# A change to a kernel

A Trainium2 kernel in Tile. Each change is traced through the code before it is run; then its result is given, and at the end why.

## The inputs

From the reference program:

~~~python
kernel_name = 'mk_adj_preln_d2_adj_512_122af1'
def setup_inputs(seed: int = 0):
    np.random.seed(seed)
    _w = jnp.asarray
    def _rec_inputs():
        import jax
        import jax.numpy as jnp
        _gk = jax.random.key(seed)
        x = -0.0002928 + 1 * jax.random.normal(jax.random.fold_in(_gk, 1), (3327, 512), jnp.float32)
        _a = jax.random.bernoulli(jax.random.fold_in(_gk, 2), 0.00480914, (3327, 3327))
        _a = jnp.logical_or(_a, jnp.swapaxes(_a, -1, -2))
        _a = jnp.logical_or(_a, jnp.eye(3327, dtype=bool))
        _af = _a.astype(jnp.float32)
        _af = _af * jax.random.uniform(jax.random.fold_in(_gk, 3), (3327, 3327), jnp.float32, 0.05, 5.41998)
        adj = _af
        return x, adj
    x, adj = _rec_inputs()
    def _L0_gnn_setup():
        import jax, jax.numpy as jnp
        import numpy as np
        N = 8192
        D = 512
        key = jax.random.key(seed)
        ks = jax.random.split(key, 6)
        s = 1.0 / np.sqrt(D)
        return {'x': jax.random.normal(ks[0], (N, D), jnp.float32), 'spatial_encoding': jax.random.normal(ks[1], (N, N), jnp.float32), 'edge_encoding': jax.random.normal(ks[2], (N, N), jnp.float32), 'Wq': jax.random.normal(ks[3], (D, D), jnp.float32) * s, 'bq': jnp.zeros((D,), jnp.float32), 'Wk': jax.random.normal(ks[4], (D, D), jnp.float32) * s, 'bk': jnp.zeros((D,), jnp.float32), 'Wv': jax.random.normal(ks[5], (D, D), jnp.float32) * s, 'bv': jnp.zeros((D,), jnp.float32)}
    _L0_gnn_all = _L0_gnn_setup()
    _L0_gnn_in = {k: v for k, v in _L0_gnn_all.items() if k in ('Wq', 'bq', 'Wk', 'bk', 'Wv', 'bv', )}
    del _L0_gnn_all
    def _L1_gnn_setup():
        import jax, jax.numpy as jnp
        import numpy as np
        N = 4096
        D_IN = 512
        D_OUT = 512
        key = jax.random.key(seed)
        k1, k2, k3 = jax.random.split(key, 3)
        X = jax.random.normal(k1, (N, D_IN), dtype=jnp.float32)
        A = jax.random.uniform(k2, (N, N), dtype=jnp.float32)
        W = jax.random.normal(k3, (D_OUT, D_IN), dtype=jnp.float32) * (1.0 / np.sqrt(D_IN))
        return {'X': X, 'A': A, 'W': W}
    _L1_gnn_all = _L1_gnn_setup()
    _L1_gnn_in = {k: v for k, v in _L1_gnn_all.items() if k in ('W', )}
    del _L1_gnn_all
    return {
        "x": x,
        "adj": adj,
        "L0_gnn_Wq": _L0_gnn_in["Wq"],
        "L0_gnn_bq": _L0_gnn_in["bq"],
        "L0_gnn_Wk": _L0_gnn_in["Wk"],
        "L0_gnn_bk": _L0_gnn_in["bk"],
        "L0_gnn_Wv": _L0_gnn_in["Wv"],
        "L0_gnn_bv": _L0_gnn_in["bv"],
        "L1_gnn_W": _L1_gnn_in["W"],
    }
~~~

## The kernel

This version passes the check below. Parts that the changes do not touch are left out, as marked.

~~~python
import itertools
import math
from contextlib import ExitStack, contextmanager
import concourse.bass as bass
import concourse.tile as tile
from concourse import mybir
from concourse.masks import make_identity
from concourse._compat import with_exitstack
F32 = mybir.dt.float32
AF = mybir.ActivationFunctionType
ALU = mybir.AluOpType
AX = mybir.AxisListType
P = 128
# ... lines 14 to 17 left out
ORDER = ("p5", "p1", "p6", "p7", "p2", "p3", "p4")
B_OF = {"p1": "B11", "p2": "B21", "p3": "B22", "p4": "T4", "p5": "T1", "p6": "T2", "p7": "T3"}
A_OF = {"p1": "A11", "p2": "A12", "p3": "S4", "p4": "A22", "p5": "S1", "p6": "S2", "p7": "S3"}
SUMS = ("S3", "S1", "S2", "S4")
HALF = 13
# ... lines 23 to 25 left out
H = tuple(n * P for n in HT)
Q = tuple(n * P // 2 for n in HT)
@with_exitstack
def graph_layers_kernel(
# ... lines 30 to 33 left out
    wq: bass.AP,
    wk: bass.AP,
    wvT: bass.AP,
    bq: bass.AP,
# ... lines 38 to 41 left out
):
    nc = tc.nc
    N = out.shape[0]
    NP, D = x.shape
    DC = D // P
    NT = NP // P
    scale = 1.0 / math.sqrt(D)
    E = D // 2
# ... lines 50 to 52 left out
    def store(dst, src, n):
        for a, z in pieces(n):
            nc.gpsimd.dma_start(dst[a:z], src[a:z])
    arena = ctx.enter_context(tc.tile_pool(name="arena", bufs=1))
    banks = ctx.enter_context(tc.tile_pool(name="banks", bufs=1, space=bass.MemoryType.PSUM))
    def large(k, shape, name):
        return arena.tile(shape, F32, name=name, tag=f"large{k}")
    def mid(k, shape, name):
        return arena.tile(shape, F32, name=name, tag=f"mid{k}")
    def half(k, shape, name):
        return arena.tile(shape, F32, name=name, tag=f"half{k}")
    def bank(k, name):
        return banks.tile([P, BW], F32, name=name, tag=f"bank{k}")
    def ring(*slots):
        turn = itertools.cycle(slots)
        def take(shape, name):
            kind, k = next(turn)
# ... lines 70 to 72 left out
    def in_order(*engines):
        traced = nc.cur_bb.bb.instructions
        before = traced[-1]
        yield
        begin = next(k for k in reversed(range(len(traced))) if traced[k] is before) + 1
# ... lines 78 to 83 left out
                                      reason="in_order")
                last[ins.engine] = ins
    const = ctx.enter_context(tc.tile_pool(name="const", bufs=1))
    dram = ctx.enter_context(tc.tile_pool(name="dram", bufs=1, space=bass.MemoryType.DRAM))
    small = ctx.enter_context(tc.tile_pool(name="small", bufs=4))
    ident = const.tile([P, P], F32, name="ident")
    make_identity(nc, ident)
    mhalf = const.tile([P, 1], F32, name="mhalf")
    nc.vector.memset(mhalf, -0.5)
    ones = const.tile([P, 1], F32, name="ones")
    nc.vector.memset(ones, 1.0)
    pad = const.tile([P, 1], F32, name="pad")
    nc.vector.memset(pad, 0.0)
    if N < NP:
        nc.gpsimd.affine_select(pad, pad, pattern=[[0, 1]], compare_op=ALU.is_gt, fill=-1000.0,
                                base=N - (NT - 1) * P, channel_multiplier=-1)
# ... lines 100 to 106 stand in the diff
    pd = [[dram.tile([P, len(E_AT), H[s]], F32, name=f"p{s}_{t}") for t in range(HALF)] for s in range(2)]
    sumd = [[dram.tile([P, len(SUMS), H[s]], F32, name=f"sum{s}_{t}") for t in range(HALF)] for s in range(2)]
    totd = dram.tile([1, NP], F32, name="totd")
    xbd = [dram.tile([P, D], F32, name=f"xb{i}") for i in range(NT)]
    x1d = [dram.tile([P, D], F32, name=f"x1d{i}") for i in range(NT)]
    rowd = [[dram.tile([P, D], F32, name=f"row{g}_{i}") for i in range(NT)] for g in range(3)]
    t2d = [[dram.tile([P, 4, P], F32, name=f"t2{g}_{t}") for t in range(PAIRS + 1)] for g in range(3)]
    def four_sums(o, g):
        yield nc.vector.tensor_add(o[:, 0:2], g[:, 0:4:3], g[:, 1:2].to_broadcast([P, 2, g.shape[-1]]))
        yield nc.vector.tensor_add(o[:, 2], o[:, 1], g[:, 0])
        yield nc.vector.tensor_add(o[:, 3], o[:, 2], g[:, 2])
    def four_differences(b):
        yield nc.vector.tensor_sub(b[4], b[0], b[1])
        yield nc.vector.tensor_add(b[5], b[3], b[4])
        yield nc.vector.tensor_sub(b[6], b[1], b[3])
        yield nc.vector.tensor_sub(b[7], b[2], b[5])
    def diagonal(a, r0, c0):
        lo, hi = max(r0, c0), min(r0 + P, c0 + a.shape[-1])
        return (slice(lo - c0, hi - c0), ident[:, lo - r0 : hi - r0]) if lo < hi else None
    def norm(src):
        st = small.tile([P, 6], F32, name="st")
        nc.vector.bn_stats(st, src)
        mv = small.tile([P, 2], F32, name="mv")
        nc.vector.bn_aggr(mv, st)
        ve = small.tile([P, 1], F32, name="ve")
        nc.vector.tensor_scalar(ve, mv[:, 1:2], EPS, None, op0=ALU.add)
        rstd = small.tile([P, 1], F32, name="rstd")
        nc.gpsimd.tensor_tensor(rstd, ve, mhalf, op=ALU.pow)
        def bias():
            nb = small.tile([P, 1], F32, name="nb")
            nc.vector.scalar_tensor_tensor(nb, mv[:, 0:1], -1.0, rstd, op0=ALU.mult, op1=ALU.mult)
            return nb
        return rstd, bias
    PACKS = ((0, 4), (4, 3), (7, 3), (10, 3))
    TURN = (1, 2, 0, 3)
    A = {"m1": 0, "p2": 1, "p4": 2, "p5": 3, "p6": 4, "p7": 5, "p3": 6}
    B = {"m1": 0, "p2": 2, "p3": 3, "p5": 4, "p6": 5, "p7": 6, "p4": 7}
    hp = [large(k, [P, 7, 2, n * P], f"hp{k}") for k, (_, n) in enumerate(PACKS)]
    def h_of(t, product, c):
        k = next(k for k, (a, n) in enumerate(PACKS) if a <= t < a + n)
        o = (t - PACKS[k][0]) * P
        return hp[k][:, A[product], c, o : o + P]
    def psum_ring(*ks):
        turn = itertools.cycle(ks)
        return lambda name: bank(next(turn), name)
    x_bank, y_bank, z_bank, tp_bank = psum_ring(0, 1), psum_ring(2, 3), psum_ring(4, 5), psum_ring(6, 7)
    class Chain:
        before = None
        def __init__(self, product, first, more, last):
            X, Y, Z = x_bank("X"), y_bank("Y"), z_bank("Z")
            product(Y, "m1", True)
            first(0, Y, -1)
            product(Z, "p5", True)
            first(3, Z, -1)
            product(X, "p2", True)
            more(0, X)
            product(Y, "p6", False)
            first(1, Y, -1)
# ... lines 165 to 167 left out
            product(Y, "p7", False)
            more(3, Y)
            def rest():
                product(Y, "p4", False)
                first(2, Y, 1)
                last()
            Chain.before = rest
        @staticmethod
        def finish():
            if Chain.before:
                Chain.before()
            Chain.before = None
    x_ring = ring(*((mid, k) for k in range(10, 15)), (half, 13), (half, 14))
    n_ring = ring(*((mid, k) for k in range(4)))
    def load_x(i, queue=nc.sync):
        xt = x_ring([P, D], "xt")
# ... lines 184 to 200 stand in the diff
            nc.tensor.matmul(ps[r], w_q[c // 2][:, c % 2, r * P : (r + 1) * P], w_k[c // 2][:, c % 2],
                             start=c == 0, stop=c == DC - 1)
# ... lines 203 to 214 stand in the diff
    def h_transposed(k):
        a, n = PACKS[k]
        for _, i in (o for o in order if o[0] == k):
            xt = first.pop(i) if i in first else load_x(i)
            rstd, bias = norm(xt)
            ht = n_ring([P, D], "ht")
            nc.scalar.activation(ht, xt, AF.Relu, bias=bias(), scale=rstd)
            nc.gpsimd.dma_start(rowd[0][i], ht)
            pt = tp_bank("tp").rearrange("p (c e) -> p c e", c=DC)
            for c in range(DC):
                nc.tensor.transpose(pt[:, c], ht[:, c * P : (c + 1) * P], ident)
            w = slice((i % HALF - a) * P, (i % HALF - a + 1) * P)
            if i < HALF:
                nc.scalar.copy(hp[k][:, 0:2, :, w], pt.rearrange("p (a c) e -> p a c e", a=2))
            else:
                nc.scalar.copy(hp[k][:, 2, :, w], pt[:, 2:4])
                nc.vector.tensor_add(hp[k][:, 3, :, w], hp[k][:, 2, :, w], pt[:, 0:2])
                nc.vector.tensor_add(hp[k][:, 5, :, w], hp[k][:, 0, :, w], pt[:, 0:2])
            nc.vector.tensor_add(xt, xt, bv_sb)
            nc.gpsimd.dma_start(xbd[i], xt)
        nc.vector.tensor_add(hp[k][:, 4], hp[k][:, 3], hp[k][:, 0])
        nc.vector.tensor_add(hp[k][:, 6], hp[k][:, 1], hp[k][:, 4])
    def project_q(k):
# ... lines 238 to 240 left out
        def chain(o):
            def product(ps, name, start):
                for c in range(2):
                    nc.tensor.matmul(ps[:, :w], M[B[name]][:, c, o * P : (o + 1) * P], hp[k][:, A[name], c],
                                     start=start and c == 0, stop=c == 1, skip_group_check=True)
            def first(j, ps, sign):
                d = 2 * (j % 2) + o
                nc.scalar.activation(qs[j][:, o, :w], ps[:, :w], AF.Identity, bias=u[:, d : d + 1], scale=float(sign))
            def more(j, ps):
                nc.vector.tensor_add(qs[j][:, o, :w], qs[j][:, o, :w], ps[:, :w])
            def last():
                if o == 1:
                    for j in range(4):
                        y, z = divmod(j, 2)
                        i = (y * HALF + a) * P
                        nc.gpsimd.dma_start(qd[:, 2 * z : 2 * z + 2, i : i + w], qs[j][:, :, :w])
            Chain(product, first, more, last)
# ... lines 258 to 263 stand in the diff
        project_q(k)
    groups = [(1, 0), (0, 0), (0, 1), (1, 1)]
    g_rings = ring(*((mid, k) for k in range(4))), ring(*((mid, k) for k in range(4, 8)))
    o_ring = ring((mid, 8), (mid, 9))
    e_ring = ring((mid, 10), (mid, 11))
    acc_ring = ring((mid, 13), (mid, 14))
    q_slots = ((0, 14, 1, 2, 3, 4, 5, 6), (7, 14, 8, 9, 10, 11, 12, 13))
    def queries(n):
        s, q = groups[n]
        wd = Q[s]
        qt = [half(k, [P, 2, Q[0]], "qt")[:, :, :wd] for k in q_slots[n % 2][:4]]
        for k in range(2):
            for y in range(2):
                c = STRIPS[s] * P + y * H[s] + q * wd
                nc.sync.dma_start(qt[2 * k + y], qd[:, 2 * k : 2 * k + 2, c : c + wd])
        return qt
    def more_queries(n, qt):
        wd = Q[groups[n][0]]
        qt += [half(k, [P, 2, Q[0]], "qt")[:, :, :wd] for k in q_slots[n % 2][4:]]
        for _ in four_differences(qt):
            yield
        nc.scalar.mul(qt[0], qt[0], -1.0)
        yield
    def adjacency(s, q, t):
        wd, c = Q[s], q * Q[s]
        g = [take([P, 2, Q[0]], f"g{k}")[:, :, :wd] for k, take in enumerate(g_rings)]
        for k in range(2):
            r0, c0 = (k * HALF + t) * P, STRIPS[s] * P
            src = adjT[r0 : r0 + P, c0 : c0 + 2 * H[s]].rearrange("p (y w) -> p y w", y=2)
            nc.sync.dma_start(g[k], src[:, :, c : c + wd])
        return g
    class Pair:
# ... lines 296 to 300 left out
        def to(self, dst):
            return dst[self.s][self.t][:, :, self.c : self.c + self.wd]
        def sum_of_adjacency(self, m):
# ... lines 304 to 313 left out
            if m == 1:
                nc.gpsimd.dma_start(self.to(sumd)[:, 0:2], self.o)
        def multiply(self, qt):
# ... lines 317 to 322 left out
            def first(n, ps, sign):
                nc.vector.scalar_tensor_tensor(a[n], a[n], 2.0, ps[:, :wd], op0=ALU.mult,
                                               op1=ALU.add if sign > 0 else ALU.subtract)
                if n == 2:
                    nc.scalar.activation(g[1], g[1], AF.Exp, **({"bias": pad} if self.t == HALF - 1 else {}))
                    nc.gpsimd.dma_start(self.to(pd)[:, 0:2], g[1])
                beside[{0: 0, 3: 1, 1: 3, 2: 4}[n]]()
            def more(n, ps):
# ... lines 331 to 333 left out
                beside[{0: 2, 1: 5, 3: 6}[n]]()
            Chain(product, first, more, lambda: None)
# ... lines 336 to 338 left out
        def s1(self):
            s1 = self.g[0][:, 1]
            nc.vector.tensor_add(s1, s1, self.g[1][:, 1])
            nc.gpsimd.dma_start(self.to(pd)[:, 2:4], self.g[0])
        def s2(self):
            nc.vector.tensor_add(self.e[:, 1], self.g[0][:, 0], self.g[0][:, 1])
            nc.gpsimd.dma_start(self.to(pd)[:, 4:6], self.e)
        def s4(self):
            self.last = fours[:, self.t % 2, : self.wd]
            nc.vector.tensor_add(self.last, self.e[:, 1], self.g[1][:, 0])
            nc.gpsimd.dma_start(self.to(pd)[:, 6], self.last)
# ... lines 350 to 357 left out
        def total(self, m, own=None):
            if self.t < HALF - 1:
                return
            acc, ps = Pair.acc, own or tp_bank("tot")
# ... lines 362 to 370 left out
    fours = mid(12, [P, 2, Q[0]], "s4")
# ... lines 372 to 375 left out
    def beside_of(k):
        def on(j, what, *args):
            if 0 <= j < len(steps):
                getattr(pairs[j], what)(*args)
        def difference():
            if k < len(steps) and steps[k][1] >= 6:
                next(more_of, None)
# ... lines 383 to 391 left out
    coming = queries(0)
    for _ in more_queries(0, coming):
        pass
# ... lines 395 to 399 left out
    with in_order(*(e.engine for e in (nc.vector, nc.tensor, nc.gpsimd, nc.sync))):
        for k, (n, t) in enumerate(steps):
            if t == 0:
                qt = coming
            fetch(k + 2)
            if t == 2 and n + 1 < len(groups):
                coming = queries(n + 1)
                more_of = more_queries(n + 1, coming)
            beside = beside_of(k)
            pairs[k].multiply(qt)
        k = len(steps)
        beside = beside_of(k)
        for what in beside[:2]:
            what()
        Chain.finish()
        for what in (*beside[5:], *beside_of(k + 1)[:2]):
            what()
    def totals():
        for m in range(2):
            pairs[len(steps_of_scores) - 1].total(m, bank(ROLE["p8"], "tot"))
        nc.sync.dma_start(tot, totd[0].rearrange("(i p) -> p i", p=P))
    steps_of_scores = steps
    ROLE = {"p1": 0, "p6": 2, "p7": 4, "p5": 6, "p2": 7, "p3": 1, "p4": 5, "p8": 3}
    def seven():
        return {r: bank(ROLE[r], r) for r in ("p1", "p6", "p7", "p5", "p2", "p3", "p4")}
    verdict = []
    def judge():
        if N < NP:
            other = small.tile([P, 1], F32, name="other")
            nc.vector.tensor_sub(other, tot[:, NT - 2 : NT - 1], tot[:, NT - 1 :])
            nc.vector.scalar_tensor_tensor(tot[:, NT - 1 :], other, padding, tot[:, NT - 1 :], op0=ALU.mult, op1=ALU.add)
# ... lines 431 to 433 left out
        nc.vector.scalar_tensor_tensor(good, tot, LARGE, within, op0=ALU.is_le, op1=ALU.mult)
# ... lines 435 to 437 left out
        ps = bank(ROLE["p8"], "p8")
# ... lines 439 to 441 left out
        verdict.append(ps)
    def judged():
        ps, one = verdict[0], small.tile([1, 4], F32, name="one")
        nc.vector.reduce_sum(one[:, 0:1], ps[:1, :NT], axis=AX.X)
        nc.vector.tensor_reduce(one[:, 1:2], ps[:1, P : 2 * P], axis=AX.X, op=ALU.max)
        nc.vector.tensor_reduce(one[:, 2:3], ps[:1, 2 * P : 3 * P], axis=AX.X, op=ALU.min)
        nc.vector.scalar_tensor_tensor(one[:, 3:4], one[:, 2:3], RATIO, one[:, 1:2], op0=ALU.mult, op1=ALU.is_ge)
        nc.vector.scalar_tensor_tensor(one[:, 3:4], one[:, 0:1], NT * P - 0.5, one[:, 3:4], op0=ALU.is_ge, op1=ALU.mult)
        nc.vector.tensor_scalar(bad, one[:, 3:4], 0.5, None, op0=ALU.is_lt)
    sd = const.tile([P, NT], F32, name="sd")
    rs = const.tile([P, NT], F32, name="rs")
    nsd = const.tile([P, NT], F32, name="nsd")
    nrs = const.tile([P, NT], F32, name="nrs")
    W = []
    def weights(src):
# ... lines 457 to 459 left out
        for z in range(2):
            for y in range(2):
                block = src[z * E : (z + 1) * E, y * E : (y + 1) * E]
                nc.sync.dma_start(W[2 * z + y], block.rearrange("(c p) e -> p c e", p=P))
        differences.append(four_differences(W))
    differences = []
    def difference():
        next(differences[-1])
    def turn_sign():
        nc.scalar.mul(W[0], W[0], -1.0)
# ... lines 470 to 477 left out
    def prepared():
        nc.vector.reciprocal(rs, tot)
        nc.vector.tensor_scalar(nrs, rs, -1.0, None, op0=ALU.mult)
        nc.vector.tensor_scalar(dg, dg, 1.0, None, op0=ALU.add)
        nc.gpsimd.tensor_tensor(sd, dg, mh, op=ALU.pow)
        nc.scalar.mul(nsd, sd, -1.0)
    parts = {}
    def view(k, j):
        if k not in parts:
            n = PACKS[k][1]
            parts[k] = large(k, [P, n, 4, Q[0]], f"part{k}")
        return parts[k][:, j]
    def turns(*views):
        turn = itertools.cycle(views)
        return lambda: view(*next(turn))
# ... lines 493 to 497 left out
    def set_up():
        free = [view(k, j)[:, 2 * m : 2 * m + 2] for k, j in ((2, 2), (3, 0), (3, 1), (3, 2)) for m in range(2)]
        free = [f.rearrange("p a w -> p (a w)") for f in free] + [mid(k, [P, H[0]], f"ct{k}") for k in range(10)]
        for s in range(2):
            cts[s] = [[free.pop()[:, : H[s]] for d in range(DC)] for y in range(2)]
        cts["to"] = [free.pop() for k in range(2)]
    spare = [(mid, k) for k in range(10, 15)]
# ... lines 505 to 508 left out
    xr_last = ring(*((half, k) for k in (4, 5, 6, 7)), (mid, 10), (mid, 11))
    out_last = ring((half, 12), (half, 13), *spare[2:], (half, 14))
    def left(g, s, what, t):
        js = [HALF - 1] if t is None else [t, t + PAIRS]
        a = a_ring().rearrange("p a w -> p (a w)")[:, : len(js) * H[s]].rearrange("p (k w) -> p k w", k=len(js))
        for k, j in enumerate(js):
            if g == 0:
                nc.sync.dma_start(a[:, k], pd[s][j][:, E_AT[what], :])
                continue
            if what in SUMS:
                nc.sync.dma_start(a[:, k], sumd[s][j][:, SUMS.index(what), :])
                continue
            y, z = int(what[1]) - 1, int(what[2]) - 1
# ... lines 522 to 527 left out
    class Right:
        def __init__(self, g, r, t):
            self.g, self.r = g, r
            self.its = (HALF - 1,) if t is None else (t, t + PAIRS)
            self.n = len(self.its)
            self.t2 = t2d[g][PAIRS if t is None else t]
        def rows(self, dst, h, z):
            for k, i in enumerate(self.its):
                src = rowd[self.g][h * HALF + i]
                nc.sync.dma_start(dst[:, k], src if z is None else src[:, z * E : (z + 1) * E])
        def load(self):
            n, r = self.n, self.r
            self.b = b_ring([P, 8, P], "b")
            self.own = self.b[:, 0 : 2 * n].rearrange("p (k z) e -> p k (z e)", k=n)
            if r in ("p5", "p6"):
                self.two = r_ring([P, 2, D], "rows")[:, :n]
                self.rows(self.two, 0, None)
            if r in ("p7", "p4"):
                self.one = r_ring([P, 2, E], "rows")[:, :n]
                if r == "p7":
                    self.rows(self.one, 1, 1)
                else:
                    nc.sync.dma_start(self.one, self.t2[:, 0 : 2 * n].rearrange("p (k z) e -> p k (z e)", k=n))
            if r != "p5":
                self.rows(self.own, *{"p1": (0, 0), "p6": (1, 1), "p7": (0, 1), "p2": (1, 0), "p3": (1, 1), "p4": (1, 0)}[r])
# ... lines 553 to 568 stand in the diff
        def load(self):
            self.a = left(self.g, self.s, A_OF[self.r], self.t)
        def sums(self):
            if self.t is None:
                return
            self.o = o_ring3()[:, :, : Q[self.s]]
            yield from four_sums(self.o, self.a.rearrange("p k y w -> p (k y) w"))
        def multiply(self, ps):
            a, b, w = self.a, self.right.b, Q[self.s]
            if self.t is None:
                for k, (y, z) in enumerate(((0, 0), (0, 1), (1, 0), (1, 1))):
                    yield nc.tensor.matmul(ps[("p2", "p3", "p4", "p8")[k]][:, :w], b[:, z], a[:, 0, y],
                                           start=k == 3, stop=True)
                return
            o = self.o
            for r, i, m in (
                ("p1", 0, a[:, 0, 0]), ("p6", 5, o[:, 2]), ("p7", 6, o[:, 0]), ("p5", 4, o[:, 1]),
                ("p2", 2, a[:, 1, 0]), ("p3", 3, o[:, 3]), ("p4", 7, a[:, 1, 1]),
            ):
                yield nc.tensor.matmul(ps[r][:, :w], b[:, i], m, start=self.t == 0,
                                       stop=self.t == PAIRS - 1 and r in ("p1", "p5", "p6", "p7"))
    def gather(ct, r, s, ps):
# ... lines 591 to 593 left out
        place = {"p5": (1, 1), "p1": (0, 0)}.get(r)
        if place:
            to = region(*place)
        else:
            to = [cts["to"][k][:, :hw] for k in range(2)]
        p = {k: v[:, :qw] for k, v in ps.items()}
        lo, hi = slice(0, qw), slice(qw, hw)
        r11, r12, r21, r22 = region(0, 0), region(0, 1), region(1, 0), region(1, 1)
        def settle(w):
            for k in range(2):
                if r == "p6":
                    nc.vector.tensor_sub(r12[k][:, w], to[k][:, w], r11[k][:, w])
                elif r == "p7":
                    nc.vector.tensor_add(r21[k][:, w], to[k][:, w], r12[k][:, w])
                    nc.vector.tensor_sub(r12[k][:, w], r22[k][:, w], r12[k][:, w])
                    nc.vector.tensor_sub(r22[k][:, w], r21[k][:, w], r22[k][:, w])
                elif not place:
                    into = {"p2": r11, "p3": r12, "p4": r21}[r]
                    nc.vector.tensor_add(into[k][:, w], into[k][:, w], to[k][:, w])
        c11, c12, c21, c22 = to[0][:, lo], to[1][:, lo], to[0][:, hi], to[1][:, hi]
        nc.scalar.copy(c11, p["p1"])
        nc.vector.tensor_sub(c22, p["p6"], c11)
        nc.vector.tensor_add(c21, c22, p["p7"])
        nc.vector.tensor_sub(c12, c22, p["p5"])
        nc.vector.tensor_sub(c22, c21, p["p5"])
        nc.vector.tensor_add(c11, c11, p["p2"])
        nc.vector.tensor_sub(c12, p["p3"], c12)
        if r == "p4" and s == 1:
            settle(lo)
        nc.vector.tensor_add(c21, c21, p["p4"])
        nc.vector.tensor_add(c22, c22, p["p8"])
        return lambda: settle(hi if r == "p4" and s == 1 else slice(0, hw))
# ... lines 626 to 628 left out
    class Job:
        def __init__(self, k, s, j):
            self.k, self.s, self.j = k, s, j
        def load(self):
            s, j, w = self.s, self.j, H[self.s]
            self.a, self.b = (job_ring([P, H[0]], "job")[:, :w] for _ in range(2))
            r0, c0 = (self.k * HALF + j) * P, STRIPS[s] * P
            nc.sync.dma_start(self.a, sumd[s][j][:, 1 + self.k])
            nc.sync.dma_start(self.b, adjT[r0 : r0 + P, c0 : c0 + w])
            self.d = diagonal(self.b, r0, c0)
        def make(self):
            nc.vector.tensor_add(self.a, self.a, self.b)
            if self.d:
                nc.vector.tensor_add(self.a[:, self.d[0]], self.a[:, self.d[0]], self.d[1])
            nc.gpsimd.dma_start(sumd[self.s][self.j][:, 2 + self.k], self.a)
    PARTS = (("p2", 1, True, 0, 1), ("m1", 0, True, 0, -1), ("p5", 1, False, 3, -1), ("p6", 0, False, 1, -1),
             ("p3", 1, False, 1, 1), ("p7", 0, False, 3, 1), ("p4", 0, False, 2, 1))
    class Weighted:
        def __init__(self, *its):
            self.its = its
        def sums(self):
            a11, a12, a21, a22 = self.blocks = [
                [cts[s][y][2 * z + c][:, k * P : (k + 1) * P] for c in range(2)]
                for s, y, k in map(where, self.its) for z in range(2)
            ]
# ... lines 654 to 660 stand in the diff
            name, k, new, _, _ = PARTS[j]
            left = {"m1": 0, "p2": 1, "p4": 3}.get(name)
            for c in range(2):
# ... lines 664 to 703 stand in the diff
    xrs = {}
    def finish_load(i, z=(0, 1), spot=None):
        c0, c1 = z[0] * E, (z[-1] + 1) * E
        xrs[i] = (xr_ring if spot is None else xr_last)([P, D], "xr")
        nc.scalar.dma_start(xrs[i][:, c0:c1], x1d[i][:, c0:c1])
    def finish(i, z=(0, 1), spot=None):
        s, y, k = where(i)
        n = min(P, N - i * P)
        c0, c1 = z[0] * E, (z[-1] + 1) * E
        xr = xrs[i]
        pt = bank(ROLE["p8"] if spot is None else spot, "pt")
        for d in range(c0 // P, c1 // P):
            nc.tensor.transpose(pt[:, d * P : (d + 1) * P], cts[s][y][d][:, k * P : (k + 1) * P], ident)
        o = (out_ring if spot is None else out_last)([P, D], "r")
        nc.scalar.activation(o[:, c0:c1], pt[:, c0:c1], AF.Relu, scale=sd[:, i : i + 1])
        nc.vector.tensor_add(o[:, c0:c1], o[:, c0:c1], xr[:, c0:c1])
# ... lines 720 to 726 left out
    def at(k, what, *args):
        between.setdefault(k, []).append((what, args))
    early = []
    for g in range(3):
        for n, r in enumerate(ORDER):
            for t, e in enumerate(every):
                k = number_of(g, n, 0, t)
                rh = rights[g, r, e]
                lead, make = (3, 2) if g and n == 0 else (5, 3)
                for what, when in ((rh.load, k - lead), (rh.make, k - make)):
                    if when < 0:
                        early.append(what)
                    else:
                        at(when, what)
    jobs = [Job(k, s, j) for k in range(2) for s in range(2) for j in range(HALF)]
    k0, k1 = number_of(0, 0, 1, 0), number_of(1, 5, 0, 0) - 4
    for n, job in enumerate(jobs):
# ... lines 744 to 761 stand in the diff
            (0, 6, 0, 1): (4, 5), (0, 6, 0, 3): (6, 14), (0, 6, 0, 5): (15, 16),
            (0, 6, 1, 2): (7, 8), (0, 6, 1, 3): (9, 10), (0, 6, 1, 5): (11, 12),
            (1, 0, 0, 2): (13, 19), (1, 0, 0, 4): (20, 21),
            (1, 0, 1, 1): (22, 23), (1, 0, 1, 3): (24, 25), (1, 0, 1, 5): (17, 18),
        }.items():
            pair(g, number_of(g + n, r, s, t), *its)
    for t, i in {2: 0, 3: 1, 4: 2, 5: 3}.items():
        rows(number_of(2, 5, 1, t), i)
    for t, i in enumerate((4, 5, 6, 14, 15, 16)):
        rows(number_of(2, 6, 0, t), i)
    for t, its in {1: (7,), 2: (8, 9), 3: (10,), 4: (11, 12), 5: (13,)}.items():
        for i in its:
            rows(number_of(2, 6, 1, t), i)
    for t, i in enumerate((17, 18, 19)):
        rows(number_of(2, 6, 1, t), i)
    for t, i in enumerate(range(20, NT)):
        rows(number_of(2, 4, 0, t), i, (1,))
    for k, what in ((1, totals), (2, prepare), (6, prepared), (8, judge), (9, judged)):
        at(k, what)
    at(number_of(1, 1, 0, 4), weights, w1T)
    for k in (number_of(0, 1, 0, 0), number_of(1, 2, 0, 0)):
        for n in range(4):
            at(k + n, difference)
        at(k + 4, turn_sign)
# ... lines 786 to 796 stand in the diff
            steps[k + 3].load()
        if step.t == 0:
            banks_of.update(seven())
        if not cts:
            set_up()
        if step.t is None:
            banks_of["p8"] = bank(ROLE["p8"], "p8")
        w = weighted.get(k)
        sums = steps[k + 2].sums() if k + 2 < len(steps) else iter(())
        others = between.get(k, ())
        if w is None:
            for _ in step.multiply(banks_of):
                pass
            rest = gather(cts[step.s], step.r, step.s, banks_of) if step.t is None else None
            for _ in sums:
# ... lines 812 to 833 stand in the diff
        for k in range(last):
            run(k)
    for k in range(last, len(steps)):
        run(k)
    for i in range(20, NT):
        finish_load(i, (0,), True)
    for n, i in enumerate(range(20, NT)):
        finish(i, (0,), (0, 2, 4, 6, 7, 1)[n])
@with_exitstack
def general_kernel(
    ctx: ExitStack,
    tc: tile.TileContext,
    x: bass.AP,
    adj: bass.AP,
    adjT: bass.AP,
    wq: bass.AP,
    wk: bass.AP,
    wvT: bass.AP,
    bq: bass.AP,
# ... lines 853 to 855 left out
):
    nc = tc.nc
    N, D = x.shape
    DC = D // P
    NT = (N + P - 1) // P
    NB = (N + BW - 1) // BW
    TB = BW // P
    scale = 1.0 / math.sqrt(D)
# ... lines 864 to 872 left out
    def load(dst, src, n):
        for a, z in pieces(n):
            nc.sync.dma_start(dst[a:z], src[a:z])
    def store(dst, src, n):
        for a, z in pieces(n):
            nc.gpsimd.dma_start(dst[a:z], src[a:z])
    const = ctx.enter_context(tc.tile_pool(name="const", bufs=1))
    held = ctx.enter_context(tc.tile_pool(name="held", bufs=1))
    work = ctx.enter_context(tc.tile_pool(name="work", bufs=2))
    psum = ctx.enter_context(tc.tile_pool(name="psum", bufs=2, space=bass.MemoryType.PSUM))
    dram = ctx.enter_context(tc.tile_pool(name="dram", bufs=1, space=bass.MemoryType.DRAM))
# ... lines 884 to 887 left out
    bq_sb = const.tile([P, DC], F32, name="bq_sb")
    nc.sync.dma_start(bq_sb, bq)
# ... lines 890 to 895 left out
    def layernorm(dst, src, n):
        st = work.tile([P, 6], F32, name="st")
        nc.vector.bn_stats(st[:n], src)
# ... lines 899 to 901 left out
        nc.vector.tensor_scalar(ve[:n], mv[:n, 1:2], EPS, None, op0=ALU.add)
        rstd = work.tile([P, 1], F32, name="rstd")
        nc.gpsimd.tensor_tensor(rstd[:n], ve[:n], mhalf[:n], op=ALU.pow)
        nc.vector.tensor_scalar(dst, src, mv[:n, 0:1], rstd[:n], op0=ALU.subtract, op1=ALU.mult)
    with tc.tile_pool(name="kv", bufs=1) as kv:
        hT = [kv.tile([P, DC, width(b)], F32, name=f"hT{b}") for b in range(NB)]
        v = [kv.tile([P, D], F32, name=f"v{i}") for i in range(NT)]
        with tc.tile_pool(name="proj", bufs=1) as proj:
            def load_x(i):
                xt = proj.tile([P, D], F32, name="xt", bufs=4)
                load(xt, x[i * P : i * P + rows(i)], rows(i))
                return xt
            first = [load_x(i) for i in tiles_of(0)]
            w = {}
            def weight(nm, src, tag):
                w[nm] = proj.tile([P, DC, D], F32, name=f"w{nm}", tag=tag)
                nc.sync.dma_start(w[nm], src.rearrange("(c p) o -> p c o", p=P))
            weight("q", wq, "wqv")
            weight("k", wk, "wk")
# ... lines 921 to 924 left out
            def merged():
# ... lines 926 to 931 left out
                for r in range(DC):
                    ps = psum.tile([P, D], F32, name="mm", bufs=4)
                    for c in range(DC):
                        nc.tensor.matmul(ps[:, :1], w["k"][:, c, r * P : (r + 1) * P], bq_sb[:, c : c + 1],
                                         start=c == 0, stop=c == DC - 1)
                    nc.vector.tensor_copy(u[:, r : r + 1], ps[:, :1])
            def h_transposed(b):
                for i in tiles_of(b):
                    n, t = rows(i), i % TB
                    xt = first[i] if b == 0 else load_x(i)
                    layernorm(xt[:n], xt[:n], n)
                    pt = psum.tile([P, DC, P], F32, name="tp")
                    for c in range(DC):
                        nc.tensor.transpose(pt[:, c, :n], xt[:n, c * P : (c + 1) * P], ident[:n, :n])
                    nc.scalar.activation(hT[b][:, :, t * P : t * P + n], pt[:, :, :n], AF.Relu)
            def project(b):
                wd = width(b)
                for o in range(DC):
# ... lines 950 to 953 left out
                    nc.vector.tensor_scalar(qh[b][:, o, :wd], ps[:, :wd], u[:, o : o + 1], scale / 2,
                                            op0=ALU.add, op1=ALU.mult)
# ... lines 956 to 971 left out
        S = {}
        def scores(i):
# ... lines 974 to 977 left out
            for c in range(NB):
                wd = width(c)
                s = sp.tile([P, BW], F32, name="s")
                load(s[:n, :wd], adj[i * P : i * P + n, c * BW : c * BW + wd], n)
                ch.append(s)
            xt = work.tile([P, D], F32, name="xr")
            load(xt[:n], x[i * P : i * P + n], n)
            for c in range(NB):
# ... lines 986 to 990 left out
                nc.vector.tensor_tensor_reduce(ch[c][:n, :wd], ch[c][:n, :wd], ps[:n, :wd], 2.0, LOWEST,
                                               op0=ALU.add, op1=ALU.max, accum_out=mx[:n, c : c + 1])
            nmx = work.tile([P, 1], F32, name="nmx")
            nc.vector.tensor_reduce(nmx[:n], mx[:n], axis=AX.X, op=ALU.max, negate=True)
            sums = work.tile([P, NB], F32, name="sums")
            for c in range(NB):
                wd = width(c)
                nc.scalar.activation(ch[c][:n, :wd], ch[c][:n, :wd], AF.Exp, bias=nmx[:n],
                                     accum_out=sums[:n, c : c + 1])
            tot = work.tile([P, 1], F32, name="tot")
            nc.vector.reduce_sum(tot[:n], sums[:n], axis=AX.X)
            rs = work.tile([P, 1], F32, name="rs")
            nc.vector.reciprocal(rs[:n], tot[:n])
            S[i] = ch, xt, rs
# ... lines 1005 to 1018 left out
        def attend(i):
            n = rows(i)
            _, xt, rs = S[i]
# ... lines 1022 to 1030 left out
            nc.vector.scalar_tensor_tensor(xt[:n], ps[:n], rs[:n], xt[:n], op0=ALU.mult, op1=ALU.add)
            store(x1d[i], xt[:n], n)
            y = work.tile([P, D], F32, name="y", bufs=1)
            layernorm(y[:n], xt[:n], n)
# ... lines 1035 to 1042 left out
    with tc.tile_pool(name="conv", bufs=1) as conv:
# ... lines 1044 to 1047 left out
        sd = [conv.tile([P, 1], F32, name=f"sd{i}") for i in range(NT)]
        def chunk(j, b, diagonal):
            m, wd = rows(j), width(b)
            a = conv.tile([P, BW], F32, name="a", bufs=12)
            load(a[:m, :wd], adjT[j * P : j * P + m, b * BW : b * BW + wd], m)
            if j // TB == b:
# ... lines 1054 to 1056 left out
                if diagonal:
                    junk = conv.tile([P, P], F32, name="junk", bufs=2)
                    nc.vector.scalar_tensor_tensor(junk[:m, :m], blk, 1.0, ident[:m, :m], op0=ALU.mult,
                                                   op1=ALU.mult, accum_out=dg[j][:m])
                    nc.gpsimd.tensor_tensor(sd[j][:m], dg[j][:m], mhalf[:m], op=ALU.pow)
            return a
        def temp(b, axt):
            for i in tiles_of(b):
# ... lines 1065 to 1069 left out
                nc.vector.tensor_scalar(ts[i][:n], ps[:n], sd[i][:n], None, op0=ALU.mult)
        waiting = None
        for b in range(NB):
            wd = width(b)
            acc = [psum.tile([P, BW], F32, name="mm", bufs=4) for _ in range(DC)]
# ... lines 1075 to 1087 left out
        for b in range(NB):
            its = tiles_of(b)
            acc = [psum.tile([P, D], F32, name="mm", bufs=4) for _ in its]
            res = []
            for i in its:
                xr = conv.tile([P, D], F32, name="x1", bufs=8)
                load(xr, x1d[i], rows(i))
                res.append(xr)
            for j in range(NT):
                m = rows(j)
                a = chunk(j, b, False)
                for t, i in enumerate(its):
# ... lines 1100 to 1105 left out
            for t, i in enumerate(its):
                n = rows(i)
                r = conv.tile([P, D], F32, name="r", bufs=4)
                nc.scalar.activation(r[:n], acc[t][:n], AF.Relu, scale=sd[i][:n])
                nc.vector.tensor_add(r[:n], r[:n], res[t][:n])
                store(out[i * P : i * P + n], r[:n], n)
def kernel(x, adj, L0_gnn_Wq, L0_gnn_bq, L0_gnn_Wk, L0_gnn_bk, L0_gnn_Wv, L0_gnn_bv, L1_gnn_W):
    import numpy as np
    import concourse.bacc as bacc
    from concourse.bass_utils import run_bass_kernel_spmd
# ... lines 1116 to 1127 left out
    ins = {
# ... lines 1129 to 1131 left out
        "wq": plain(L0_gnn_Wq),
        "wk": plain(L0_gnn_Wk),
        "wvT": turned(L0_gnn_Wv),
        "bq": columns(L0_gnn_bq),
# ... lines 1136 to 1139 left out
    args, arrays = [], {}
    for name, a in ins.items():
        arrays[f"in_{name}_dram"] = a
        args.append(nc.dram_tensor(f"in_{name}_dram", a.shape, mybir.dt.from_np(a.dtype), kind="ExternalInput").ap())
    out = nc.dram_tensor("out_dram", x.shape, F32, kind="ExternalOutput").ap()
    with tile.TileContext(nc) as tc:
        with tc.tile_pool(name="flag", bufs=1) as flag:
            bad = flag.tile([1, 1], mybir.dt.int32, name="bad")
            x_in, adj_in, *rest = args
# ... lines 1149 to 1153 left out
~~~

## The check

Each version is built for the chip and then run in the instruction-level simulator with its race detector on. The run must end, and the outputs must be finite and agree with the reference within bounds. A version can fail by a data race, a semaphore race, a deadlock, NaN or inf, wrong values, a read of memory that it has not written, or a refusal by the build. The simulator fills memory that was never written with NaN and refuses most reads of bytes that still belong to an earlier tile. Tile gives a tile its slot at its first write; tiles of one tag take their slots in the order in which the code first writes them, while other ready work may be reordered; a deadlock over slots is found when the kernel is built.

## Change 1, to the kernel above

~~~diff
--- before.py
+++ after.py
@@ -100,7 +100,6 @@
     padding = const.tile([P, 1], F32, name="padding")
     nc.vector.tensor_scalar(padding, pad, -1e-3, None, op0=ALU.mult)
     bq_sb = const.tile([P, DC], F32, name="bq_sb")
-    nc.sync.dma_start(bq_sb, bq)
     tot = const.tile([P, NT], F32, name="tot")
     E_AT = {"A12": 0, "A22": 1, "A11": 2, "S1": 3, "S3": 4, "S2": 5, "S4": 6}
     qd = dram.tile([P, DC, NP], F32, name="qd")
@@ -184,17 +183,26 @@
         queue.dma_start(xt, x[i * P : (i + 1) * P])
         return xt
     order = [(k, t + y * HALF) for k in TURN for t in range(PACKS[k][0], sum(PACKS[k])) for y in range(2)]
-    first = {i: load_x(i, nc.scalar) for _, i in order[:6]}
     def blocks(slots, name):
         return [b[:, k] for b in (half(j, [P, 2, 2, E], name) for j in slots) for k in range(2)]
     w_q, w_k = ([half(k, [P, 2, D], name) for k in slots] for name, slots in (("wq", (0, 1)), ("wk", (2, 3))))
+    first = {}
     for c in range(DC):
-        for w, src in ((w_q, wq), (w_k, wk)):
-            nc.sync.dma_start(w[c // 2][:, c % 2], src[c * P : (c + 1) * P])
+        for w, src, queue in ((w_q, wq, nc.sync), (w_k, wk, nc.scalar)):
+            queue.dma_start(w[c // 2][:, c % 2], src[c * P : (c + 1) * P])
+        if c > 0:
+            for (_, i), queue in zip(order[2 * c - 2 : 2 * c], (nc.sync, nc.scalar)):
+                first[i] = load_x(i, queue)
+    nc.sync.dma_start(bq_sb, bq)
     bv_sb = half(12, [P, D], "bv_sb")
     nc.scalar.dma_start(bv_sb, bass.AP(tensor=bv.tensor, offset=bv.offset, ap=[[0, P], [1, D]]))
     M = blocks(range(4, 8), "M")
     u = const.tile([P, DC], F32, name="u")
+    zero = mid(9, [P, P], "zero")
+    nc.vector.memset(zero, 0.0)
+    idle = bank(5, "idle")
+    for _ in range(8):
+        nc.tensor.matmul(idle[:, :P], zero, zero, start=True, stop=True)
     ps = [bank(k, "mm") for k in range(DC)]
     for c in range(DC):
         for r in range(DC):
@@ -203,12 +211,6 @@
     for r in range(DC):
         for z in range(2):
             nc.scalar.mul(M[2 * (r // 2) + z][:, r % 2], ps[r][:, z * E : (z + 1) * E], scale)
-    pu = bank(4, "pu")
-    for r in range(DC):
-        for c in range(DC):
-            nc.tensor.matmul(pu[:, r : r + 1], w_k[c // 2][:, c % 2, r * P : (r + 1) * P], bq_sb[:, c : c + 1],
-                             start=c == 0, stop=c == DC - 1)
-    nc.vector.tensor_scalar(u, pu[:, :DC], scale, None, op0=ALU.mult)
     for _ in four_differences(M):
         pass
     nc.scalar.mul(M[0], M[0], -1.0)
@@ -258,6 +260,12 @@
         for o in range(2):
             chain(o)
     h_transposed(TURN[0])
+    pu = bank(4, "pu")
+    for r in range(DC):
+        for c in range(DC):
+            nc.tensor.matmul(pu[:, r : r + 1], w_k[c // 2][:, c % 2, r * P : (r + 1) * P], bq_sb[:, c : c + 1],
+                             start=c == 0, stop=c == DC - 1)
+    nc.vector.tensor_scalar(u, pu[:, :DC], scale, None, op0=ALU.mult)
     for k, then in itertools.zip_longest(TURN, TURN[1:]):
         if then is not None:
             h_transposed(then)
@@ -553,16 +561,15 @@
         def make(self):
             own, r = self.own, self.r
             if r == "p5":
-                nc.vector.tensor_sub(own, self.two[:, :, 0:E], self.two[:, :, E:D])
+                yield nc.vector.tensor_sub(own, self.two[:, :, 0:E], self.two[:, :, E:D])
             if r == "p6":
-                nc.vector.tensor_add(own, own, self.two[:, :, 0:E])
-                nc.vector.tensor_sub(own, own, self.two[:, :, E:D])
+                yield nc.vector.tensor_add(own, own, self.two[:, :, 0:E])
+                yield nc.vector.tensor_sub(own, own, self.two[:, :, E:D])
                 nc.gpsimd.dma_start(self.t2[:, 0 : 2 * self.n], self.b[:, 0 : 2 * self.n])
             if r in ("p7", "p4"):
-                nc.vector.tensor_sub(own, own, self.one)
+                yield nc.vector.tensor_sub(own, own, self.one)
             if self.n == 2:
-                for _ in four_differences([self.b[:, k] for k in range(8)]):
-                    pass
+                yield from four_differences([self.b[:, k] for k in range(8)])
     class Step:
         def __init__(self, g, r, s, t, right):
             self.g, self.r, self.s, self.t, self.right = g, r, s, t, right
@@ -654,7 +661,7 @@
             self.o = half(11, [P, 4, 2, P], "rows")
             for k, x, y in ((1, a21, a22), (2, None, a11), (3, None, a12), (0, a11, a21)):
                 for c in range(2):
-                    nc.vector.tensor_add(self.o[:, k, c], self.o[:, {2: 1, 3: 2}[k], c] if x is None else x[c], y[c])
+                    yield nc.vector.tensor_add(self.o[:, k, c], self.o[:, {2: 1, 3: 2}[k], c] if x is None else x[c], y[c])
         def start(self):
             self.ps = bank(ROLE["p8"], "pw").rearrange("p (k e) -> p k e", k=2)
         def multiply(self, j):
@@ -664,40 +671,40 @@
                 a = self.o[:, {"p7": 0, "p5": 1, "p6": 2, "p3": 3}[name], c] if left is None else self.blocks[left][c]
                 nc.tensor.matmul(self.ps[:, k], a, W[B[name]][:, c], start=new and c == 0, stop=c == 1,
                                  skip_group_check=True)
-        def part(self, j):
-            _, k, _, n, sign = PARTS[j]
+        def read(self, j):
+            name, k, _, n, sign = PARTS[j]
             i = self.its[n // 2]
-            return self.to[n // 2][:, n % 2 * E : (n % 2 + 1) * E], slice(i, i + 1), self.ps[:, k], sign
+            to, ps = self.to[n // 2][:, n % 2 * E : (n % 2 + 1) * E], self.ps[:, k]
+            scale = self.scales[sign][:, i : i + 1]
+            if name in ("p2", "p5", "p6", "p4"):
+                nc.scalar.mul(to, ps, scale)
+            else:
+                nc.vector.scalar_tensor_tensor(to, ps, scale, to, op0=ALU.mult, op1=ALU.add)
     class Attended(Weighted):
+        scales = {1: rs, -1: nrs}
         places = itertools.cycle(((0, 1), (2, 3)))
-        def load(self):
+        def start(self):
+            super().start()
             v = view(2, 1).rearrange("p a w -> p (a w)")
             places = [*(v[:, n * D : (n + 1) * D] for n in range(3)), W[1].rearrange("p a e -> p (a e)")]
             self.to = [places[n] for n in next(Attended.places)]
-            for i, xt in zip(self.its, self.to):
-                nc.scalar.dma_start(xt, xbd[i])
-        def read(self, j):
-            to, i, ps, sign = self.part(j)
-            nc.vector.scalar_tensor_tensor(to, ps, (rs if sign > 0 else nrs)[:, i], to, op0=ALU.mult, op1=ALU.add)
         def close(self):
             for i, xt in zip(self.its, self.to):
+                nc.gpsimd.dma_start(xt, xbd[i], accum_op=ALU.add)
+        def norm(self):
+            self.normed = []
+            for i, xt in zip(self.its, self.to):
                 nc.gpsimd.dma_start(x1d[i], xt)
-        def norm(self, k):
-            self.normed = getattr(self, "normed", []) + [norm(self.to[k])]
+                self.normed.append(norm(xt))
         def then(self):
             for i, xt, (rstd, bias) in zip(self.its, self.to, self.normed):
                 nc.scalar.activation(xt, xt, AF.Relu, bias=bias(), scale=rstd)
                 nc.gpsimd.dma_start(rowd[1][i], xt)
     class Temp(Weighted):
-        def load(self):
+        scales = {1: sd, -1: nsd}
+        def start(self):
+            super().start()
             self.to = [ts_ring([P, D], "ts") for _ in self.its]
-        def read(self, j):
-            to, i, ps, sign = self.part(j)
-            scale = (sd if sign > 0 else nsd)[:, i]
-            if PARTS[j][0] in ("p2", "p5", "p6", "p4"):
-                nc.scalar.mul(to, ps, scale)
-            else:
-                nc.vector.scalar_tensor_tensor(to, ps, scale, to, op0=ALU.mult, op1=ALU.add)
         def close(self):
             for i, ts in zip(self.its, self.to):
                 nc.gpsimd.dma_start(rowd[2][i], ts)
@@ -744,18 +751,16 @@
         k = k0 + n * (k1 - k0) // len(jobs)
         at(k, job.load)
         at(k + 2, job.make)
-    weighted = {}
+    weighted, coming = {}, {}
     def rows(k, i, *z):
         at(k - 1, finish_load, i, *z)
         at(k, finish, i, *z)
     def pair(g, k, *its):
         w = weighted[k] = (Attended, Temp)[g](*its)
-        at(k - 1, w.load)
-        at(k - 1, w.sums)
+        coming.setdefault(k - 1, []).append((w.sums, ()))
         if g == 0:
-            at(k + 1, w.norm, 0)
-            at(k + 1, w.norm, 1)
-            at(k + 1, w.then)
+            at(k + 1, w.norm)
+            at(k + 2, w.then)
     for g in range(2):
         for (n, r, s, t), its in {
             (0, 5, 1, 2): (0, 1), (0, 5, 1, 4): (2, 3),
@@ -786,11 +791,15 @@
     for k in range(3):
         steps[k].load()
     for what in early:
-        what()
+        for _ in what() or ():
+            pass
     for k in range(2):
         for _ in steps[k].sums():
             pass
     banks_of = {}
+    def flow(tasks):
+        for what, args in tasks:
+            yield from what(*args) or (None,)
     def run(k):
         step = steps[k]
         if k + 3 < len(steps):
@@ -812,22 +821,19 @@
                 pass
             if rest:
                 rest()
-            for what, args in others:
-                what(*args)
+            for _ in flow((*others, *coming.get(k, ()))):
+                pass
             return
+        beside = itertools.chain(sums, flow(others))
         w.start()
-        done, n = 0, 3 + len(others)
         for j, _ in enumerate(itertools.chain((None,), step.multiply(banks_of))):
             if j != len(PARTS) - 1:
                 w.multiply(min(j, len(PARTS) - 1))
                 w.read(min(j, len(PARTS) - 1))
-            while done < j * n // len(PARTS):
-                if done < 3:
-                    next(sums, None)
-                else:
-                    what, args = others[done - 3]
-                    what(*args)
-                done += 1
+            for _ in itertools.islice(beside, 2):
+                pass
+        for _ in itertools.chain(beside, flow(coming.get(k, ()))):
+            pass
         w.close()
     last = number_of(2, 6, 1, 0)
     with in_order(*(e.engine for e in (nc.vector, nc.tensor, nc.gpsimd, nc.scalar, nc.sync))):
~~~

### Trace

1. The diff, hunk by hunk.
 - The `bq_sb` load moves from the top to after the weight loads.
 - `w_q` loads go on sync and `w_k` on scalar; six `load_x` calls are interleaved, in `x_ring` slots. `zero` is new in tag mid9, and `idle` in bank 5 with eight matmuls.
 - `pu` (bank 4) and the write of `u` move behind `h_transposed(TURN[0])`.
 - `Right.make` and `Weighted.sums` (tag half11) become generators.
 - `part` and the two `read` methods become one `Weighted.read` with a `scales` dict.
 - `Attended` drops its `xbd` load. `close` adds `xbd[i]` by an accumulating DMA; `norm` stores `x1d` and treats both tiles.
 - `w.sums` moves into `coming`; `then` moves to k+2.
 - `early`, `flow` and `run` consume generators.

2. Are the same six x tiles loaded? c=1 takes `order[0:2]`, c=2 `order[2:4]`, c=3 `order[4:6]`, each through `first[i] = load_x(i, queue)`. That is six tiles in the seven-slot ring, in the old order. `first.pop(i)` finds each. `w_q` and `w_k` still receive c=0..3 each.

3. Does `zero` or `idle` meet a live tile? mid9 is outside `n_ring` (0 to 3) and `x_ring` (10 to 14), and `o_ring` takes mid9 only later. A memset on Vector writes `zero` in full before the matmuls, so no operand is unwritten. All eight matmuls use `start=True` on the same 128 columns of bank 5, from one engine. The `mm` tiles hold banks 0 to 3 and transposes 6 and 7; the next bank 5 user is a `Z`, a later tile of the same tag. Nobody reads `idle`.

4. Is `u` written before its first read? The reader is `first` in `project_q`, with `bias=u[:, d : d + 1]`. The first `project_q(k)` comes in the loop after the moved block. Inside that block `bq_sb` and all of `w_k` have been loaded. `h_transposed(TURN[0])` touches mids 0 to 3, the x ring, hp and banks 6 and 7, so half2 and half3 still hold `w_k`. `pu` takes bank 4 before the first `Z` does. This closes.

5. Is every half row in `Attended` written before it is added to? `to` is no longer preloaded. Through `PARTS`: p2 (n=0) uses `nc.scalar.mul`, a write; m1 (n=0) adds; p5 (n=3) writes; p6 (n=1) writes; p3 (n=1) adds; p7 (n=3) adds; p4 (n=2) writes. Each of n=0..3 is written first, by exactly the four names in the tuple, and n=0,1 fill `to[0]`, n=2,3 fill `to[1]`. No stale or NaN byte survives. `scales` picks `rs` or `nrs`, [P, 1] SBUF columns written by `prepared` at step 6, long before the first pair. A class body can read these enclosing names. Scalar and Vector may both read PSUM.

6. Is the accumulating DMA legal and ordered? `nc.gpsimd.dma_start(xt, xbd[i], accum_op=ALU.add)` issues from GpSimd; the Trainium skill's DMA page ties per-element accumulate to SWDGE, and both sides are fp32. That page also warns that nothing protects the bytes between the accumulate's read and write. Earlier writers of `xt` are the `mul` and `scalar_tensor_tensor` instructions; the DMA writes `xt`, so the tracked write-after-write dependence waits on both engines. Later readers, the `x1d` store and `bn_stats` in `norm` at k+1, depend on its completion. `xbd[i]` was written in `h_transposed` through a DRAM tile. The value is the former x + bv + sum in another addition order, so only rounding differs.

7. Does a place get reused too early? Places alternate (0,1) and (2,3). The tightest run is (0,6,1,2), (0,6,1,3), (0,6,1,5): call the first step k, so the third is k+3 and shares the first's place. The first pair's `norm` is at k+1 and `then` at k+2, before k+3. Place 3 is `W[1]`, which `B` never names as an operand; `weights(w1T)` comes at (1,1,0,4), while the pair at (1,0,1,5) finishes `then` two steps later, at (1,1,0,0). The order holds.

8. Is `rowd[1]` stored before `Right.rows` loads it, now a step later? With seven steps per group (t=0..5, then None), g=1 p5 loads come three steps ahead. t=1 needs rows 1 and 7: (7,8) at (0,6,1,2) stores at (0,6,1,4), and the load is at (0,6,1,5). t=3 needs 9: stored at (0,6,1,5), loaded at (1,0,0,0). t=5 needs 11: (11,12) at (0,6,1,5) stores at (1,0,0,0), loaded at (1,0,0,2). t=0 needs 6, from (0,6,0,3), loaded at (0,6,1,4). p6 reads rows from 13 up no earlier than (1,1,1,2), after (17,18) stored at (1,1,0,0). All writers come first in program order.

9. Small-pool pressure: at k+2 of the consecutive pairs, `then` of the first is registered before `norm` of the second. Even together, four `mv` and four `rstd` are live at most, against `bufs=4`. `nb` is used at once.

10. Does half11 get rewritten while in use? At a weighted step followed by another, `coming.get(k)` runs after the loop's eight trips: j=0..5 and j=7 call `multiply`, and j=6 is skipped. So the new `self.o` is written after the last read of the old one. Step sums run at two per trip from j=0. The old loop could also emit sums while this step's `o` had reads left (at j=3, `o[:, 1]` was still to come), so the rotation already tolerates that overlap; the ring lines themselves are left out.

11. Is any generator left unfinished? `islice(beside, 2)` draws from one shared chain, and the final `for` exhausts it with `coming`. `what(*args) or (None,)` passes a generator through, even an empty one such as p1's `make` with n=1, and turns None into one turn. The `t2` store in p6 sits between yields and is reached. `early` drains `make` too. The plain path flattens `others` and `coming`. `coming` was a query list earlier, but its last use is over.

12. Could the in-order chains form a cycle? `close` on GpSimd waits for ACT and Vector reads of this step's products, which wait on matmuls traced before them. Every slot's next first write is traced after the previous tile's last access, as found above, so no wait points backwards.

13. Weighing: no step leads to a failure. The riskiest new access is the accumulate into `xt`, closed by the `mul` that first writes each half in `Weighted.read` and by `norm` coming only at k+1 behind the tracked DMA. What remains is the unseen ring lines and the builder's handling of `accum_op`. The forecast is a pass.

Verdict before the run: it passes the check (chance of passing: 83 in 100).

### Result

The version passed the check. It also gave the right result on a Trainium2 chip.

## Why change 1 passed

A near version deadlocked:

~~~text
DeadlockException: Deadlock detected!
Tile rows_5978 (needed by I-5979, InstTensorTensor from kernel.py::664) is waiting for a slot of tag 'half11' of pool 'arena' (bufs=1); all of that tag's slots are held by rows_5950.
If the tiles on a line above must be live at the same time, raise bufs= for their tag or give some of them another tag.
  line 1151, in kernel: with tile.TileContext(nc) as tc:
~~~

From that version to this one:

~~~diff
--- before.py
+++ after.py
@@ -752,5 +752,5 @@
         at(k, job.load)
         at(k + 2, job.make)
-    weighted = {}
+    weighted, coming = {}, {}
     def rows(k, i, *z):
         at(k - 1, finish_load, i, *z)
@@ -758,5 +758,5 @@
     def pair(g, k, *its):
         w = weighted[k] = (Attended, Temp)[g](*its)
-        at(k - 1, w.sums)
+        coming.setdefault(k - 1, []).append((w.sums, ()))
         if g == 0:
             at(k + 1, w.norm)
@@ -822,5 +822,5 @@
             if rest:
                 rest()
-            for _ in flow(others):
+            for _ in flow((*others, *coming.get(k, ()))):
                 pass
             return
@@ -833,5 +833,5 @@
             for _ in itertools.islice(beside, 2):
                 pass
-        for _ in beside:
+        for _ in itertools.chain(beside, flow(coming.get(k, ()))):
             pass
         w.close()
~~~

`Weighted.sums` takes its tile with `half(11, [P, 4, 2, P], "rows")`, and the arena has `bufs=1`, so the next pair's first `tensor_add` must wait until the last matmul on the old tile is done. Step (0,6,1,2) is weighted and is followed directly by weighted (0,6,1,3), so the tile is renewed inside a weighted step. There `multiply` still reads `self.o` for p5, p6, p3 and p7, at j = 2 to 5.

The near version queued `w.sums` with `at(k - 1, w.sums)`. It therefore entered `beside` and could be emitted by `islice(beside, 2)` while those trips were running. Its message shows this: `rows_5978`, needed by the `InstTensorTensor` I-5979, waits for `half11`, held by `rows_5950`. `in_order` keeps Vector's traced order, so a blocked add stops the later Vector `read`s. Likely the remaining matmuls, which share the bank, wait for one of those reads; the message does not print this part of the cycle.

The passing version puts `w.sums` into `coming` and runs `flow(coming.get(k, ()))` after the eight trips. The last read of the old tile is then traced ahead of the new tile's first write. The rule, one slot per `bufs=1` tag under a kept engine order, comes from the code and the message.

The trace in hindsight. The forecast was right. Step 10 decided it: eight trips, `multiply` at j = 0 to 5 and 7, and `coming` drained after them; the recount agrees. Step 12 overreaches with "Every slot's next first write is traced after the previous tile's last access, as found above": that was found for half11, the `Attended` places and the set-up tags of steps 3 and 4, not for every ring, while step 10 itself allows overlap in `o_ring3`, whose lines are left out. Step 13's "riskiest new access is the accumulate into `xt`" is not what the near run shows; half11 was. Steps 2, 5, 7 and 8 recount correctly, given the seven steps per group. Step 10's remark on `o_ring3` rested on left-out lines. The passing result settles the doubts over those rings and over the build of `accum_op`; the chip run also gave the right result.

To carry over. When a change turns work into a generator interleaved with a loop, check for each `bufs=1` tag it allocates that the old tile's last reader is traced before the new tile's first write, above all where two such steps are adjacent and engine order is fixed.
